# A change to a kernel

A Trainium2 kernel in raw Bass. Each change is traced through the code before it is run; then its result is given, and at the end why.

## The inputs

From the reference program:

~~~python
kernel_name = 'mk_conv_seq_d1_conv_nchw256_6c61c6'
~~~

The reference program's inputs, by name, type and shape:

~~~text
x: float32 [8, 256, 96, 96]
L0_conv_qkv_w: float32 [768, 256]
L0_conv_qkv_b: float32 [768]
L0_conv_proj_w: float32 [256, 256]
L0_conv_proj_b: float32 [256]
L0_conv_lpe_w: float32 [256, 1, 3, 3]
L0_conv_lpe_b: float32 [256]
L0_conv_lpe_scale: float32 [1]
L0_conv_rpb_table: float32 [529, 8]
L0_conv_ec_w: float32 [1, 1, 3, 3]
L0_conv_bn1_g: float32 [1]
L0_conv_bn1_b: float32 [1]
L0_conv_nl_w: float32 [1, 1]
L0_conv_nl_b: float32 [1]
L0_conv_fr_w: float32 [256, 256, 1, 1]
L0_conv_bn2_g: float32 [256]
L0_conv_bn2_b: float32 [256]
~~~

## The kernel

This version passes the check below. Parts that the changes do not touch are left out, as marked.

~~~python
import math
from contextlib import ExitStack
import numpy as np
import concourse.bass as bass
from concourse import mybir
from concourse.alu_op_type import AluOpType as ALU
ACT = mybir.ActivationFunctionType
AX = mybir.AxisListType
F32 = mybir.dt.float32
U32 = mybir.dt.uint32
C, H, W = 256, 96, 96
HEADS, WS, HD = 8, 12, 32
L = WS * WS
HL = L // 2
CT = C // 128
HG = 4
LC = 5
QN = 2 * L + 16
NS = H // WS
NP = W // (2 * WS)
NT = NP * 4
SW = WS * W
SCALE = HD ** -0.5
NCH = C // 4
NG = H // 4
HW = H * W
BIG = 3.0e38
# ... lines 28 to 52 left out
def build(nc, a, out, B):
    NSTRIP = B * NS
    yscr = nc.dram_tensor("y_scratch", [B, C, HW], F32, kind="Internal").ap()
    bscr = nc.dram_tensor("bias_scratch", [L, HEADS, L], F32, kind="Internal").ap()
    x = a["x"]
    with ExitStack() as ctx:
        def sb(name, shape):
            return ctx.enter_context(nc.sbuf_tensor(name, shape, F32))
        def sem(name):
            return ctx.enter_context(nc.semaphore(name))
        wqkv = sb("wqkv", [128, CT, 3 * C])
# ... lines 64 to 81 left out
        AH = sb("AH", [128, C * 96])
        xs = [sb(f"xs{i}", [128, CT, WS + 2, W]) for i in range(2)]
        WORKN = 17544
        work = sb("work", [128, WORKN])
        used = {}
        def carve(phase, *shape):
            n = int(np.prod(shape))
            at = used.get(phase, 0)
            used[phase] = at + n
            assert at + n <= WORKN, (phase, at + n)
            v = work[:, at:at + n]
            names = "abcd"[:len(shape)]
            return v if len(shape) == 1 else v.rearrange(
                f"p ({' '.join(names)}) -> p {' '.join(names)}", **dict(zip(names[1:], shape[1:])))
        A = AH[0:96, :].rearrange("p (c h) -> p c h", h=96)
        xw = [carve("a", CT, QN) for _ in range(2)]
        q_sb = [carve("a", CT, QN) for _ in range(2)]
        k_sb = [carve("a", CT, 2 * L) for _ in range(2)]
        v_sb = [carve("a", 2, 2, C) for _ in range(2)]
        qbd = [carve("a", LC, HG, 32) for _ in range(2)]
        sp = [carve("a", LC, L) for _ in range(4)]
        pt = [carve("a", LC, 2, 128) for _ in range(2)]
        ostrip = carve("a", CT, WS, W)
        lpe = carve("a", CT, WS, W)
        mn = [carve("a", LC) for _ in range(4)]
        den = [carve("a", LC) for _ in range(4)]
        rden = [carve("a", LC) for _ in range(4)]
        mrow = carve("a", WS)
        rowt = [carve("a", C) for _ in range(2)]
# ... lines 111 to 116 left out
        ys = [carve("f", CT, 384) for _ in range(2)]
        stats = carve("f", CT, NG, 6)
        ag = carve("f", CT, 2)
        xg = [carve("n", 16, 96) for _ in range(8)]
# ... lines 121 to 130 left out
        cmap = carve("n", B, 96)
        le = carve("n", B, 96)
        sc = carve("n", 32)
        st6 = carve("n", B, 6)
        accb = carve("n", B)
        ngb = carve("n", B)
        ones = carve("n", 96)
        ones96 = carve("n", 96)
        NB1 = A[:, 0:128, :]
        NF = AH[:, 128 * 96:128 * 96 + 96 * 96].rearrange("p (k l) -> p k l", l=96)
        ps = ctx.enter_context(nc.psum_tensor("ps", [128, 8, 512], F32))
        psS = [ps[:, 0:2, :], ps[:, 2:4, :]]
        psT = [4, 5]
        psO, psM = 6, 7
        S = {n: sem(n) for n in (
            "consts_in taps_in setup_vec setup_pool bias_rows bias_in "
            "n_st1 n_b1 n_st2 n_f n_chain n_r n_e n_free n_erow n_emt n_et n_ec "
            "m_band m_conv m_cmap m_chain m_mean_in m_mean m_var_in m_var m_sqrt_in m_sqrt m_ab m_le m_pool "
            "m_ng m_sig m_done "
            "xs_in0 xs_in1 xw_ready piece piece_out qbd_ready scores sb_ready exp_done rden_ready norm_done "
            "ptrans pt_a pt_d av o_out lpe_step row_ps row_mask a_row mrow_ready image_done "
            "f1 b1_ready f2 abs_ready tg_ready gate_ready g_ready i1 h_ready xc_in0 xc_in1 zps z_ready yps y_ready "
            "stat y_out0 y_out1 agg_step "
            "bnf_step bnf_sqrt_in bnf_sqrt bnf_ready").split()}
        n_x = [sem(f"n_x{i}") for i in range(8)]
        f_in = [sem(f"f_in{i}") for i in range(8)]
        f_gelu = [sem(f"f_gelu{i}") for i in range(8)]
        f_out = [sem(f"f_out{i}") for i in range(8)]
        fb = [AH[:, 2304 * i:2304 * (i + 1)] for i in range(8)]
        NCONST, NTAPS, NBIAS = 15, 6, 4 * LC
        def bc(v, n):
            return v.rearrange("(a n) -> a n", a=1).broadcast_to([n, v.shape[0]])
        def wait_apart(eng, *waits):
            values = [v if isinstance(v, int) else eng.snap(v) for _, v in waits]
            for value in values:
                eng.compute_val(value)
            eng.wait_ge(S["consts_in"], 16 * NCONST)
            for (which, _), value in zip(waits, values):
                eng.wait_ge(which, value)
        def pieces_at(t, last):
            p, k = (t + 1) // 4 + 1, (t + 1) % 4
            return [6 * p + 2 * k, 6 * p + 2 * k + 1] if k < 3 and not (last and p >= NP) else []
        def each_strip(eng, strip):
            with eng.Fori(0, NS - 1) as s:
                strip(s, False)
            strip(NS - 1, True)
        def each_strip_by_parity(eng, strip):
            with eng.Fori(0, NS // 2 - 1) as i:
                strip(i * 2, 0, False)
                strip(i * 2 + 1, 1, False)
            strip(NS - 2, 0, False)
            strip(NS - 1, 1, True)
        block = ctx.enter_context(nc.Block())
        @block.sync
        def _(sy):
# ... lines 186 to 198 left out
            ):
                sy.dma_start(dst, src).then_inc(S["consts_in"], 16)
            for dst, src in ((taps[0:96], a["ec_w"]), (sc[0:96, 0:1], a["bn1_g"]), (sc[0:96, 1:2], a["bn1_b"]),
                             (sc[0:96, 2:3], a["nl_w"]), (sc[0:96, 3:4], a["nl_b"]), (sc[0:96, 4:5], a["lpe_scale"])):
                sy.dma_start(dst, bc(src, 96)).then_inc(S["taps_in"], 16)
            def load_units(b, first):
                for ct in range(CT):
                    u = b * CT + ct
                    for g in range(8):
                        if not first or ct:
                            sy.wait_ge(S["n_st1"], u * 32 + 4 * (g + 1) - 32)
                        sy.dma_start(xg[g][0:96],
                                     x[bass.ds(b, 1), ct * 128 + 16 * g:ct * 128 + 16 * g + 16]
                                     .rearrange("b c h w -> h (b c) w")).then_inc(n_x[g], 16)
# ... lines 213 to 216 left out
            def load_strip(b, s, par, where):
                xi = x[bass.ds(b, 1)].rearrange("b (t p) h w -> p (b t) h w", p=128)
                rows = [(0, s * WS - 1, 1), (1, s * WS, WS), (WS + 1, s * WS + WS, 1)]
                for at, r0, n in rows:
                    if (where == "top" and at == 0) or (where == "bottom" and at == WS + 1):
                        src = a["c_zero"].rearrange("p (t h w) -> p t h w", t=CT, h=1)
                        n = 1
                    else:
                        src = xi[:, :, bass.ds(r0, n), :]
                    sy.dma_start(xs[par][:, :, at:at + n, :], src).then_inc(S[f"xs_in{par}"], 16)
            def after_strip(b, s):
                n = b * NS + s
                wait_apart(sy, (S["xw_ready"], n * NP - NP), (S["lpe_step"], n * 18 - 18))
            load_strip(0, 0, 0, "top")
            load_strip(0, 1, 1, "inner")
            sy.wait_ge(S["m_done"], 1)
            def image(b, last):
                with sy.Fori(1, NS // 2 - 1) as i:
# ... lines 235 to 237 left out
                for par, where in enumerate(("inner", "bottom")):
                    after_strip(b, NS - 2 + par)
                    load_strip(b, NS - 2 + par, par, where)
                wait_apart(sy, (S["image_done"], b * 4 + 4))
                if not last:
                    load_strip(b + 1, 0, 0, "top")
                    load_strip(b + 1, 1, 1, "inner")
                xi = x[bass.ds(b, 1)].rearrange("b (t p) h w -> p (b t) (h w)", p=128)
                yi = yscr[bass.ds(b, 1)].rearrange("b (t p) n -> p (b t) n", p=128)
                def load_x(g, par):
                    sy.dma_start(xc[par], xi[:, :, bass.ds(g * 384, 384)]).then_inc(S[f"xc_in{par}"], 16)
                def store_y(g, par):
                    wait_apart(sy, (S["y_ready"], b * NG + g + 1))
                    sy.dma_start(yi[:, :, bass.ds(g * 384, 384)], ys[par]).then_inc(S[f"y_out{par}"], 16)
                load_x(0, 0)
                load_x(1, 1)
                with sy.Fori(0, NG // 2 - 1) as i:
                    for par in range(2):
                        store_y(i * 2 + par, par)
                        load_x(i * 2 + 2 + par, par)
                for par in range(2):
                    store_y(NG - 2 + par, par)
                wait_apart(sy, *[(S[f"y_out{par}"], b * (NG * 8) + NG * 8) for par in range(2)],
                           (S["agg_step"], b * 7 + 7))
            if B > 1:
                with sy.Fori(0, B - 1) as b:
                    image(b, False)
            image(B - 1, True)
            def load_f(b, first):
                yi = yscr[bass.ds(b, 1)].rearrange("b (t p) n -> p (b t) n", p=128)
                for k in range(8):
                    if not first:
                        sy.wait_ge(f_out[k], b * 16)
                    sy.dma_start(fb[k], yi[:, k // 4, 2304 * (k % 4):2304 * (k % 4 + 1)]).then_inc(f_in[k], 16)
            load_f(0, True)
            if B > 1:
                with sy.Fori(1, B) as b:
                    load_f(b, False)
        @block.gpsimd
        def _(g):
            g.memset(negbias[:], 0.0).then_inc(S["setup_pool"], 1)
            g.memset(emap, 0.0).then_inc(S["setup_pool"], 1)
            g.memset(ones, 1.0).then_inc(S["setup_pool"], 1)
            g.memset(ones96[0:96], 1.0 / 96).then_inc(S["setup_pool"], 1)
            g.memset(tick[:, 3:4], 0.0).then_inc(S["setup_pool"], 1)
            g.memset(tick[:, 0:1], 0.0).then_inc(S["n_free"], 1)
            g.wait_ge(S["setup_pool"], 5)
            tab = a["rpb_rev"]
            def sum_rows(u):
                wait_apart(g, (S["n_erow"], u + 1))
                for j in range(4):
                    g.dma_start(emt[24 * j:24 * j + 24, :], erows[32 * j:32 * j + 1, :]
                                .rearrange("p (k l) -> p k l", l=96)).then_inc(S["n_emt"], 16)
            def bias_rows(r):
                with g.Fori(0, WS) as c:
                    g.dma_start(bscr[bass.ds(r * WS + c, 1)].rearrange("a h (y x) -> (a h) y x", y=WS),
                                tab[:, bass.ds(r * -1 + (WS - 1), WS), bass.ds(c * -1 + (WS - 1), WS)]
                                ).then_inc(S["bias_rows"], 16)
            both = min(WS, B * CT)
            with g.Fori(0, both) as u:
                sum_rows(u)
                bias_rows(u)
            if both < WS:
                with g.Fori(both, WS) as r:
                    bias_rows(r)
            g.wait_ge(S["bias_rows"], 16 * L)
            for c in range(LC):
                n = min(32, L - 32 * c)
                for j in range(HG):
                    g.dma_start(negbias[32 * j:32 * j + n, :, c, :],
                                bscr[32 * c:32 * c + n, j:j + HG + 1:HG, :]).then_inc(S["bias_in"], 16)
            if both < B * CT:
                with g.Fori(both, B * CT) as u:
                    sum_rows(u)
            g.wait_ge(S["m_done"], 1)
            for i in range(2):
                g.memset(xw[i][:, :, 2 * L:QN], 0.0).then_inc(S["setup_pool"], 1)
            g.wait_ge(S["setup_pool"], 7)
            with g.Fori(0, B) as b:
                def strip(s, par, last, first=False):
                    n = b * NS + s
                    def windows(p):
                        src = xs[par if p < NP else 1 - par]
                        if p == NP:
                            wait_apart(g, (S[f"xs_in{1 - par}"], (n + par) * 24 + 48))
                        if p >= 2:
                            wait_apart(g, (S["piece"], n * 24 + 6 * (p - 1)))
                        for ct in range(CT):
                            last = g.tensor_copy(
                                xw[p % 2][:, ct, 0:2 * L].rearrange("p (v h w) -> p v h w", v=2, w=WS),
                                src[:, ct, 1:WS + 1, 2 * WS * (p % NP):2 * WS * (p % NP + 1)]
                                .rearrange("p h (v w) -> p v h w", v=2))
                        last.then_inc(S["xw_ready"], 1)
                    def block_diagonal(t):
                        p, v, hg = t // 4, t // 2 % 2, t % 2
                        g.wait_ge(S["piece_out"], n * 24 + 6 * p + hg + 1)
                        if t >= 2:
                            g.wait_ge(S["scores"], n * NT + t - 1)
                        q = q_sb[p % 2][:, hg, L * v:L * v + 32 * LC].rearrange("p (c i) -> p c i", i=32)
                        g.tensor_tensor(qbd[t % 2], q.unsqueeze(2).broadcast_to([128, LC, HG, 32]),
                                        block1[:].unsqueeze(1).broadcast_to([128, LC, HG, 32]),
                                        ALU.mult).then_inc(S["qbd_ready"], 1)
                    def normalise(t):
                        g.wait_ge(S["rden_ready"], n * NT + t + 1)
                        g.tensor_tensor(sp[t % 4], sp[t % 4], rden[t % 4].unsqueeze(2).broadcast_to([128, LC, L]),
                                        ALU.mult).then_inc(S["norm_done"], 1)
                    if first:
                        wait_apart(g, (S["xs_in0"], n * 24 + 48))
                        windows(0)
                        windows(1)
                        for t in range(4):
                            block_diagonal(t)
                        normalise(0)
                        return
                    for t in range(NT):
                        if t % 4 == 1 and not (last and t // 4 + 2 >= NP):
                            windows(t // 4 + 2)
                        if not (last and t + 4 >= NT):
                            block_diagonal(t + 4)
                        if not (last and t + 1 >= NT):
                            normalise(t + 1)
                strip(0, 0, False, first=True)
                each_strip_by_parity(g, strip)
                g.wait_ge(S["norm_done"], b * (NS * NT) + NS * NT)
                g.tensor_tensor(tick[:, 0:1], tick[:, 3:4], tick[:, 3:4], ALU.add).then_inc(S["image_done"], 1)
                wait_apart(g, (S["image_done"], b * 4 + 4))
# ... lines 364 to 369 left out
                for par in range(2):
                    g.wait_ge(S[f"y_out{par}"], b * (NG * 8) + NG * 8)
                g.wait_ge(S["agg_step"], b * 7 + 7)
            with g.Fori(0, B) as b:
# ... lines 374 to 380 left out
        def _(act):
            act.wait_ge(S["consts_in"], 16 * NCONST)
            with act.Fori(0, B * CT) as u:
                for q in range(32):
                    act.wait_ge(S["n_st1"], u * 32 + q + 1)
                    act.activation(NB1[:, 4 * q:4 * q + 4, :],
                                   ps[0:96, q % 3, 0:384].rearrange("p (c k) -> p c k", k=96),
                                   ACT.Copy).then_inc(S["n_b1"], 1)
                for kk in range(24):
                    act.wait_ge(S["n_st2"], u * 24 + kk + 1)
# ... lines 391 to 394 left out
            for b in range(B):
                act.activation(cmap[0:96, b, :], ps[0:96, b // 4, 96 * (b % 4):96 * (b % 4) + 96],
                               ACT.Copy).then_inc(S["m_cmap"], 1)
            act.wait_ge(S["m_sqrt_in"], 1)
            act.activation(sc[0:96, 12:13], sc[0:96, 11:12], ACT.Sqrt).then_inc(S["m_sqrt"], 1)
# ... lines 400 to 406 left out
            act.wait_ge(S["m_le"], B)
            act.activation(le[0:96], le[0:96], ACT.Sigmoid, scale=-1.0, bias=1.0).then_inc(S["m_sig"], 1)
            act.wait_ge(S["m_done"], 1)
            with act.Fori(0, B) as b:
                def strip(s, last, first=False):
                    n = b * NS + s
                    def piece_out(i):
                        p, k = i // 6, i % 6
                        act.wait_ge(S["piece"], n * 24 + i + 1)
                        if k < 2:
                            if p >= 2:
                                act.wait_ge(S["qbd_ready"], n * NT + 4 * (p - 1))
                            o = act.activation(q_sb[p % 2][:, k, :], ps[:, psM, 0:QN], ACT.Identity,
                                               bias=nqb[:, k:k + 1], scale=-SCALE)
                        elif k < 4:
                            if p >= 2:
                                act.wait_ge(S["scores"], n * NT + 4 * (p - 1))
                            o = act.activation(k_sb[p % 2][:, k - 2, :], ps[:, psM, 0:2 * L], ACT.Identity,
                                               bias=qb[:, k:k + 1])
                        else:
                            if p >= 2:
                                act.wait_ge(S["av"], n * NT + 4 * (p - 1))
                            o = act.activation(v_sb[p % 2][0:HL, k - 4],
                                               ps[0:HL, psM, :].rearrange("p (f c) -> p f c", f=2), ACT.Copy)
                        o.then_inc(S["piece_out"], 1)
                    def exps(t):
                        for c in range(LC):
                            act.wait_ge(S["sb_ready"], n * 80 + LC * t + c + 1)
                            o = act.activation(sp[t % 4][:, c, :], sp[t % 4][:, c, :], ACT.Exp, scale=-1.0,
                                               bias=mn[t % 4][:, c:c + 1], accum_out=den[t % 4][:, c:c + 1])
                        o.then_inc(S["exp_done"], 1)
                    def pt_out(t):
                        act.wait_ge(S["ptrans"], n * 48 + 3 * t + 1)
                        if t >= 2:
                            act.wait_ge(S["av"], n * NT + t - 1)
                        act.activation(pt[t % 2][0:HL, 0:2].rearrange("p c f i -> p (c f i)"),
                                       ps[0:HL, psT[3 * t % 2], :], ACT.Copy).then_inc(S["pt_a"], 1)
                    def o_out(t):
                        p, v, hg = t // 4, t // 2 % 2, t % 2
                        w0 = 2 * WS * p + WS * v
                        act.wait_ge(S["av"], n * NT + t + 1)
                        act.activation(ostrip[:, hg, :, w0:w0 + WS],
                                       ps[:, psO, 0:L].rearrange("p (h w) -> p h w", w=WS), ACT.Identity,
                                       bias=qb[:, 4 + hg:5 + hg]).then_inc(S["o_out"], 1)
                    if first:
                        for i in range(6):
                            piece_out(i)
                        exps(0)
                        exps(1)
                        piece_out(6)
                        piece_out(7)
                        return
                    for t in range(NT):
                        if t >= 2:
                            o_out(t - 2)
                        if not (last and t + 2 >= NT):
                            exps(t + 2)
                        made = pieces_at(t, last)
                        for i in made[:-1]:
                            piece_out(i)
                        pt_out(t)
                        for i in made[-1:]:
                            piece_out(i)
                    o_out(NT - 2)
                    o_out(NT - 1)
                strip(0, False, first=True)
                each_strip(act, strip)
                act.wait_ge(S["o_out"], b * (NS * NT) + NS * NT)
                act.activation(tick[:, 1:2], tick[:, 3:4], ACT.Copy).then_inc(S["image_done"], 1)
                act.wait_ge(S["image_done"], b * 4 + 4)
                def b1_out(q, par):
                    act.wait_ge(S["f1"], b * NCH + q + 1)
                    act.activation(b1[par][0:96], ps[0:96, par, 0:388].rearrange("p (c l) -> p c l", l=97),
                                   ACT.Copy).then_inc(S["b1_ready"], 1)
                def gate(q, par):
                    act.wait_ge(S["tg_ready"], b * NCH + q + 1)
                    act.activation(tg[par][0:96], tg[par][0:96], ACT.Sigmoid, scale=5.0).then_inc(S["gate_ready"], 1)
                def h_out(q, par):
                    act.wait_ge(S["i1"], b * NCH + q + 1)
                    act.activation(A[:, bass.ds(q * 4, 4), :],
                                   ps[0:96, 4 + par, 0:384].rearrange("p (c h) -> p c h", h=96),
                                   ACT.Copy).then_inc(S["h_ready"], 1)
                b1_out(0, 0)
                b1_out(1, 1)
# ... lines 491 to 504 left out
                def y_out(g_, par, free):
                    act.wait_ge(S["yps"], b * NG + g_ + 1)
                    if free:
                        act.wait_ge(S[f"y_out{par}"], b * (NG * 8) + (g_ - par) * 8)
                    act.activation(ys[par], ps[:, 4 + 2 * par:6 + 2 * par, 0:384], ACT.Copy).then_inc(S["y_ready"], 1)
                for par in range(2):
                    y_out(par, par, False)
# ... lines 512 to 514 left out
                for par in range(2):
                    act.wait_ge(S[f"y_out{par}"], b * (NG * 8) + NG * 8)
                act.wait_ge(S["agg_step"], b * 7 + 7)
            act.wait_ge(S["bnf_sqrt_in"], 1)
# ... lines 519 to 526 left out
        def _(v):
            v.wait_ge(S["consts_in"], 16 * NCONST)
            v.tensor_scalar(nqb[:], qb[:, 0:CT], -SCALE, None, ALU.mult).then_inc(S["setup_vec"], 1)
            v.wait_ge(S["setup_pool"], 5)
            with v.Fori(0, B) as b:
                for ct in range(CT):
# ... lines 533 to 540 left out
                    v.tensor_reduce(mx[:, 0:1], mm[:, 0, :], AX.X, ALU.max).then_inc(S["n_chain"], 1)
                    v.tensor_reduce(mx[:, 1:2], mm[:, 1, :], AX.X, ALU.min).then_inc(S["n_chain"], 1)
                    v.wait_ge(S["n_chain"], base + 2)
                    v.tensor_scalar(mx[:, 2:3], mx[:, 0:1], 1e-6, None, ALU.add).then_inc(S["n_chain"], 1)
# ... lines 545 to 567 left out
            def link(ins):
                m[0] += 1
                ins.then_inc(S["m_chain"], 1)
                v.wait_ge(S["m_chain"], m[0])
# ... lines 572 to 609 left out
            with v.Fori(0, B) as b:
                def strip(s, par, last, first=False):
                    n = b * NS + s
                    def scores_out(t):
                        waits = [(S["scores"], n * NT + t + 1)]
                        if t >= 4:
                            waits.append((S["ptrans"], n * 48 + 3 * (t - 3)))
                        wait_apart(v, *waits)
                        for c in range(LC):
                            v.tensor_tensor_reduce(
                                out=sp[t % 4][:, c, :], in0=psS[t % 2][:, c // 3, L * (c % 3):L * (c % 3) + L],
                                in1=negbias[:, t % 2, c, :], scale=1.0, scalar=BIG, op0=ALU.add, op1=ALU.min,
                                accum_out=mn[t % 4][:, c:c + 1]).then_inc(S["sb_ready"], 1)
                    def recip(t):
                        v.wait_ge(S["exp_done"], n * NT + t + 1)
                        v.reciprocal(rden[t % 4], den[t % 4]).then_inc(S["rden_ready"], 1)
                    def pt_out(t):
                        for un in (1, 2):
                            v.wait_ge(S["ptrans"], n * 48 + 3 * t + un + 1)
                            if un == 1 and t >= 2:
                                v.wait_ge(S["av"], n * NT + t - 1)
                            w = 512 if un == 1 else 256
                            v.tensor_copy(pt[t % 2][0:HL, 2 * un:2 * un + w // 256].rearrange("p c f i -> p (c f i)"),
                                          ps[0:HL, psT[(3 * t + un) % 2], 0:w]).then_inc(S["pt_d"], 1)
                    taps_order = [4, 0, 1, 2, 3, 5, 6, 7, 8]
                    def lpe_step(k):
                        ct, tap = k % 2, taps_order[k // 2]
                        dy, dx = tap // 3, tap % 3
                        if k == 0:
                            v.wait_ge(S[f"xs_in{par}"], (n - par) * 24 + 48)
                        if tap == 4:
                            v.tensor_scalar(lpe[:, ct], xs[par][:, ct, 1:WS + 1, :], lw[:, ct, 4:5], lb[:, ct:ct + 1],
                                            ALU.mult, ALU.add).then_inc(S["lpe_step"], 1)
                            return
                        v.wait_ge(S["lpe_step"], n * 18 + k - 1)
                        w0, w1 = max(0, 1 - dx), min(W, W + 1 - dx)
                        v.scalar_tensor_tensor(lpe[:, ct, :, w0:w1], xs[par][:, ct, dy:dy + WS, w0 + dx - 1:w1 + dx - 1],
                                               lw[:, ct, tap:tap + 1], lpe[:, ct, :, w0:w1],
                                               ALU.mult, ALU.add).then_inc(S["lpe_step"], 1)
# ... lines 649 to 679 left out
                def centre(q, par):
                    v.wait_ge(S["f2"], b * NCH + q + 1)
                    v.tensor_copy(msb[par][0:96], ps[0:96, 2 + par, 384:388])
                    v.tensor_scalar(tg[par][0:96].rearrange("p c l -> p (c l)").bitcast(U32),
                                    ps[0:96, 2 + par, 0:384].bitcast(U32), 0x7FFFFFFF, None,
                                    ALU.bitwise_and).then_inc(S["abs_ready"], 1)
                def gated(q, par):
                    v.wait_ge(S["gate_ready"], b * NCH + q + 1)
                    v.tensor_tensor(gs[par][0:96], ps[0:96, 2 + par, 0:384].rearrange("p (c l) -> p c l", l=96),
                                    tg[par][0:96], ALU.mult).then_inc(S["g_ready"], 1)
# ... lines 690 to 698 left out
                def z_out(g_, par):
                    v.wait_ge(S[f"xc_in{par}"], b * (NG * 8) + (g_ - par) * 8 + 16)
                    v.wait_ge(S["zps"], b * NG + g_ + 1)
                    v.tensor_tensor(zs[par], ps[:, 2 * par:2 * par + 2, 0:384], xc[par], ALU.add).then_inc(S["z_ready"], 1)
                def y_stats(g_, par):
                    v.wait_ge(S["y_ready"], b * NG + g_ + 1)
                    for ct in range(CT):
                        last = v.bn_stats(stats[:, ct, bass.ds(g_, 1), :].rearrange("p g s -> p (g s)"), ys[par][:, ct, :])
                    last.then_inc(S["stat"], 1)
# ... lines 708 to 714 left out
                y_stats(NG - 1, 1)
                wait_apart(v, (S["stat"], b * NG + NG))
                base = b * 7
                for ct in range(CT):
# ... lines 719 to 726 left out
                for par in range(2):
                    v.wait_ge(S[f"y_out{par}"], b * (NG * 8) + NG * 8)
                v.wait_ge(S["agg_step"], base + 7)
            f = [0]
            def flink(ins):
                f[0] += 1
                ins.then_inc(S["bnf_step"], 1)
                v.wait_ge(S["bnf_step"], f[0])
# ... lines 735 to 744 left out
        def _(pe):
            def mmul(o, l, r, start=True, stop=True):
                return nc.tensor.matmul(o, l, r, start=start, stop=stop)
            pe.wait_ge(S["consts_in"], 16 * NCONST)
            pe.wait_ge(S["setup_pool"], 5)
            with pe.Fori(0, B * CT) as u:
                for q in range(32):
# ... lines 752 to 790 left out
            pe.wait_ge(S["m_mean_in"], 1)
            mmul(ps[0:96, 2, 0:1], ones96[0:96], sc[0:96, 7:8]).then_inc(S["m_mean"], 1)
            pe.wait_ge(S["m_var_in"], 1)
            mmul(ps[0:96, 3, 0:1], ones96[0:96], sc[0:96, 10:11]).then_inc(S["m_var"], 1)
            pe.wait_ge(S["m_le"], B)
            mmul(ps[0:96, 4, 0:B], ones96[0:96], accb[0:96]).then_inc(S["m_pool"], 1)
            pe.wait_ge(S["m_done"], 1)
            pe.wait_ge(S["setup_vec"], 2)
            with pe.Fori(0, B) as b:
                def strip(s, last, first=False):
                    n = b * NS + s
                    def piece(i):
                        p, k = i // 6, i % 6
                        if k == 0:
                            pe.wait_ge(S["xw_ready"], n * NP + p + 1)
                        if i:
                            pe.wait_ge(S["piece_out"], n * 24 + i)
                        xp = xw[p % 2]
                        if k < 4:
                            w = QN if k < 2 else 2 * L
                            for kt in range(CT):
                                last = mmul(ps[:, psM, 0:w], wqkv[:, kt, 128 * k:128 * k + 128], xp[:, kt, 0:w],
                                            start=kt == 0, stop=kt == CT - 1)
                        else:
                            for f in range(2):
                                t0 = L * (k - 4) + HL * f
                                for kt in range(CT):
                                    last = mmul(ps[0:HL, psM, C * f:C * f + C], xp[:, kt, t0:t0 + HL],
                                                wqkv[:, kt, 2 * C:3 * C], start=kt == 0, stop=kt == CT - 1)
                        last.then_inc(S["piece"], 1)
                    def score(t):
                        p, v, hg = t // 4, t // 2 % 2, t % 2
                        pe.wait_ge(S["qbd_ready"], n * NT + t + 1)
                        pe.wait_ge(S["piece_out"], n * 24 + 6 * p + 3 + hg)
                        if t >= 2:
                            pe.wait_ge(S["sb_ready"], n * 80 + LC * (t - 1))
                        for c in range(LC):
                            last = mmul(psS[t % 2][:, c // 3, L * (c % 3):L * (c % 3) + L],
                                        qbd[t % 2][:, c].rearrange("p j i -> p (j i)"),
                                        k_sb[p % 2][:, hg, L * v:L * v + L])
                        last.then_inc(S["scores"], 1)
                    def transposes(t):
                        pe.wait_ge(S["norm_done"], n * NT + t + 1)
                        for un in range(3):
                            g = 3 * t + un
                            if g >= 2:
                                t0, u0 = (g - 2) // 3, (g - 2) % 3
                                if u0 == 0:
                                    pe.wait_ge(S["pt_a"], n * NT + t0 + 1)
                                else:
                                    pe.wait_ge(S["pt_d"], n * 2 * NT + 2 * t0 + u0)
                            for c in range(2 * un, min(2 * un + 2, LC)):
                                for f in range(2):
                                    at = ((c % 2) * 2 + f) * 128
                                    last = nc.tensor.transpose(ps[0:HL, psT[g % 2], at:at + 128],
                                                               sp[t % 4][:, c, HL * f:HL * f + HL], eye[:])
                            last.then_inc(S["ptrans"], 1)
                    def attend(t):
                        p, v, hg = t // 4, t // 2 % 2, t % 2
                        pe.wait_ge(S["pt_a"], n * NT + t + 1)
                        pe.wait_ge(S["pt_d"], n * 2 * NT + 2 * t + 2)
                        pe.wait_ge(S["piece_out"], n * 24 + 6 * p + 5 + v)
                        if t >= 1:
                            pe.wait_ge(S["o_out"], n * NT + t)
                        for f in range(2):
                            for j in range(HG):
                                ch = 128 * hg + 32 * j
                                last = mmul(ps[32 * j:32 * j + 32, psO, 0:32 * LC],
                                            v_sb[p % 2][0:HL, v, f, ch:ch + 32],
                                            pt[t % 2][0:HL, :, f, 32 * j:32 * j + 32], start=f == 0, stop=f == 1)
                        last.then_inc(S["av"], 1)
                    if first:
                        for i in range(6):
                            piece(i)
                        for t in range(3):
                            score(t)
                        piece(6)
                        piece(7)
                        return
                    for t in range(NT):
                        if not (last and t + 3 >= NT):
                            score(t + 3)
                        made = pieces_at(t, last)
                        for i in made[:-1]:
                            piece(i)
                        transposes(t)
                        for i in made[-1:]:
                            piece(i)
                        if t >= 1:
                            attend(t - 1)
                    attend(NT - 1)
                    if not last:
                        pe.wait_ge(S["sb_ready"], n * 80 + LC * (NT + 3))
                    pe.wait_ge(S["o_out"], n * NT + NT)
                    pe.wait_ge(S["lpe_step"], n * 18 + 18)
                    for r in range(WS):
                        if r >= 4:
                            pe.wait_ge(S["a_row"], n * WS + r - 3)
                        for ct in range(CT):
                            nc.tensor.transpose(ps[0:96, r % 4, C + 128 * ct:C + 128 * ct + 128], lpe[:, ct, r, :], eye[:])
                        for ct in range(CT):
                            last = mmul(ps[0:96, r % 4, 0:C], ostrip[:, ct, r, :], wproj[:, ct, :],
                                        start=ct == 0, stop=ct == CT - 1)
                        last.then_inc(S["row_ps"], 1)
                    pe.wait_ge(S["a_row"], n * WS + WS)
                strip(0, False, first=True)
                each_strip(pe, strip)
                mmul(ps[0:96, psM, 0:1], eye[:, 0:96], eye[:, 0:1]).then_inc(S["image_done"], 1)
                pe.wait_ge(S["image_done"], b * 4 + 4)
                def f1(q):
                    if q >= 2:
                        pe.wait_ge(S["b1_ready"], b * NCH + q - 1)
                    for i in range(4):
                        last = mmul(ps[0:96, q % 2, 97 * i:97 * i + 97], A[:, 4 * q + i, :], dct[:])
                    last.then_inc(S["f1"], 1)
                def f2(q):
                    pe.wait_ge(S["b1_ready"], b * NCH + q + 1)
                    if q >= 2:
                        pe.wait_ge(S["g_ready"], b * NCH + q - 1)
                    mmul(ps[0:96, 2 + q % 2, 0:384], dct[:, 0:96], b1[q % 2][0:96, :, 0:96])
                    mmul(ps[0:96, 2 + q % 2, 384:388], meanm[:], b1[q % 2][0:96, :, 96]).then_inc(S["f2"], 1)
                def i1(q):
                    pe.wait_ge(S["g_ready"], b * NCH + q + 1)
                    if q >= 2:
                        pe.wait_ge(S["h_ready"], b * NCH + q - 1)
                    for i in range(4):
                        last = mmul(ps[0:96, 4 + q % 2, 96 * i:96 * i + 96], gs[q % 2][0:96, i, :], inv[:])
                    last.then_inc(S["i1"], 1)
# ... lines 919 to 930 left out
                def zrows(g):
                    if g >= 2:
                        pe.wait_ge(S["z_ready"], b * NG + g - 1)
                    for ct in range(CT):
                        for i in range(4):
                            last = mmul(ps[:, 2 * (g % 2) + ct, 96 * i:96 * i + 96],
                                        A[:, 128 * ct:128 * ct + 128, 4 * g + i], inv[:])
                    last.then_inc(S["zps"], 1)
                def yrows(g):
                    pe.wait_ge(S["z_ready"], b * NG + g + 1)
                    if g >= 2:
                        pe.wait_ge(S["y_ready"], b * NG + g - 1)
                    for mt in range(CT):
                        for kt in range(CT):
                            last = mmul(ps[:, 4 + 2 * (g % 2) + mt, 0:384], wfr[:, kt, 128 * mt:128 * mt + 128],
                                        zs[g % 2][:, kt, :], start=kt == 0, stop=kt == CT - 1)
                    last.then_inc(S["yps"], 1)
# ... lines 948 to 952 left out
                for par in range(2):
                    pe.wait_ge(S[f"y_out{par}"], b * (NG * 8) + NG * 8)
                pe.wait_ge(S["agg_step"], b * 7 + 7)
_NAMES = ("x", "wqkvT", "wprojT", "wfrT", "qkv_b", "proj_b", "lpe_w", "lpe_b", "lpe_scale", "rpb_rev", "ec_w",
# ... lines 957 to 970 left out
def kernel(**inputs):
    import concourse.bacc as _bacc
    from concourse.bass_utils import run_bass_kernel_spmd as _run
    arrays = lay_out(inputs)
    B = arrays["x"].shape[0]
    nc = _bacc.Bacc("TRN2", target_bir_lowering=False, num_devices=1)
    aps = {k: nc.dram_tensor(f"in_{k}", v.shape, mybir.dt.from_np(v.dtype), kind="ExternalInput").ap()
           for k, v in arrays.items()}
    out = nc.dram_tensor("out_0", (B, C, HW), F32, kind="ExternalOutput").ap()
    build(nc, aps, out, B)
    r = _run(nc, [{f"in_{k}": v for k, v in arrays.items()}], core_ids=[0])
    return r.results[0]["out_0"].reshape(B, C, H, W)
~~~

## The check

Each version is built for the chip and then run in the instruction-level simulator with its race detector on. The run must end, and the outputs must be finite and agree with the reference within bounds. A version can fail by a data race, a semaphore race, a deadlock, NaN or inf, wrong values, a read of memory that it has not written, or a refusal by the build. The simulator fills memory that was never written with NaN and refuses most reads of bytes that still belong to an earlier tile.

## Change 1, to the kernel above

~~~diff
--- before.py
+++ after.py
@@ -140,8 +140,9 @@
         NF = AH[:, 128 * 96:128 * 96 + 96 * 96].rearrange("p (k l) -> p k l", l=96)
         ps = ctx.enter_context(nc.psum_tensor("ps", [128, 8, 512], F32))
         psS = [ps[:, 0:2, :], ps[:, 2:4, :]]
-        psT = [4, 5]
-        psO, psM = 6, 7
+        psT = [4, 5, 6]
+        psO = ps[:, 3, 2 * L:2 * L + 32 * LC]
+        psM = 7
         S = {n: sem(n) for n in (
             "consts_in taps_in setup_vec setup_pool bias_rows bias_in "
             "n_st1 n_b1 n_st2 n_f n_chain n_r n_e n_free n_erow n_emt n_et n_ec "
@@ -440,13 +441,13 @@
                         if t >= 2:
                             act.wait_ge(S["av"], n * NT + t - 1)
                         act.activation(pt[t % 2][0:HL, 0:2].rearrange("p c f i -> p (c f i)"),
-                                       ps[0:HL, psT[3 * t % 2], :], ACT.Copy).then_inc(S["pt_a"], 1)
+                                       ps[0:HL, psT[0], :], ACT.Copy).then_inc(S["pt_a"], 1)
                     def o_out(t):
                         p, v, hg = t // 4, t // 2 % 2, t % 2
                         w0 = 2 * WS * p + WS * v
                         act.wait_ge(S["av"], n * NT + t + 1)
                         act.activation(ostrip[:, hg, :, w0:w0 + WS],
-                                       ps[:, psO, 0:L].rearrange("p (h w) -> p h w", w=WS), ACT.Identity,
+                                       psO[:, 0:L].rearrange("p (h w) -> p h w", w=WS), ACT.Identity,
                                        bias=qb[:, 4 + hg:5 + hg]).then_inc(S["o_out"], 1)
                     if first:
                         for i in range(6):
@@ -459,11 +460,11 @@
                     for t in range(NT):
                         if t >= 2:
                             o_out(t - 2)
-                        if not (last and t + 2 >= NT):
-                            exps(t + 2)
                         made = pieces_at(t, last)
                         for i in made[:-1]:
                             piece_out(i)
+                        if not (last and t + 2 >= NT):
+                            exps(t + 2)
                         pt_out(t)
                         for i in made[-1:]:
                             piece_out(i)
@@ -630,7 +631,7 @@
                                 v.wait_ge(S["av"], n * NT + t - 1)
                             w = 512 if un == 1 else 256
                             v.tensor_copy(pt[t % 2][0:HL, 2 * un:2 * un + w // 256].rearrange("p c f i -> p (c f i)"),
-                                          ps[0:HL, psT[(3 * t + un) % 2], 0:w]).then_inc(S["pt_d"], 1)
+                                          ps[0:HL, psT[un], 0:w]).then_inc(S["pt_d"], 1)
                     taps_order = [4, 0, 1, 2, 3, 5, 6, 7, 8]
                     def lpe_step(k):
                         ct, tap = k % 2, taps_order[k // 2]
@@ -832,17 +833,15 @@
                     def transposes(t):
                         pe.wait_ge(S["norm_done"], n * NT + t + 1)
                         for un in range(3):
-                            g = 3 * t + un
-                            if g >= 2:
-                                t0, u0 = (g - 2) // 3, (g - 2) % 3
-                                if u0 == 0:
-                                    pe.wait_ge(S["pt_a"], n * NT + t0 + 1)
+                            if t >= 1:
+                                if un == 0:
+                                    pe.wait_ge(S["pt_a"], n * NT + t)
                                 else:
-                                    pe.wait_ge(S["pt_d"], n * 2 * NT + 2 * t0 + u0)
+                                    pe.wait_ge(S["pt_d"], n * 2 * NT + 2 * (t - 1) + un)
                             for c in range(2 * un, min(2 * un + 2, LC)):
                                 for f in range(2):
                                     at = ((c % 2) * 2 + f) * 128
-                                    last = nc.tensor.transpose(ps[0:HL, psT[g % 2], at:at + 128],
+                                    last = nc.tensor.transpose(ps[0:HL, psT[un], at:at + 128],
                                                                sp[t % 4][:, c, HL * f:HL * f + HL], eye[:])
                             last.then_inc(S["ptrans"], 1)
                     def attend(t):
@@ -855,7 +854,7 @@
                         for f in range(2):
                             for j in range(HG):
                                 ch = 128 * hg + 32 * j
-                                last = mmul(ps[32 * j:32 * j + 32, psO, 0:32 * LC],
+                                last = mmul(psO[32 * j:32 * j + 32, :],
                                             v_sb[p % 2][0:HL, v, f, ch:ch + 32],
                                             pt[t % 2][0:HL, :, f, 32 * j:32 * j + 32], start=f == 0, stop=f == 1)
                         last.then_inc(S["av"], 1)
@@ -868,11 +867,11 @@
                         piece(7)
                         return
                     for t in range(NT):
-                        if not (last and t + 3 >= NT):
-                            score(t + 3)
                         made = pieces_at(t, last)
                         for i in made[:-1]:
                             piece(i)
+                        if not (last and t + 3 >= NT):
+                            score(t + 3)
                         transposes(t)
                         for i in made[-1:]:
                             piece(i)
~~~

### Trace

1. The diff, hunk by hunk.
 - PSUM map: `psT` grows to banks 4, 5, 6. `psO` becomes a view of bank 3. With L=144 and LC=5 it covers columns 288 to 447. `psM` stays at 7.
 - ACT `pt_out` reads `psT[0]`.
 - ACT `o_out` reads `psO[:, 0:L]`, bank 3 columns 288 to 431.
 - ACT loop: `exps(t + 2)` moves behind `piece_out` of `made[:-1]`.
 - DVE `pt_out` reads `psT[un]`, banks 5 and 6.
 - PE `transposes`: unit un writes bank 4+un and waits on `pt_a` or `pt_d` of tile t-1.
 - PE `attend` writes `psO[32j:32j+32, :]`, semaphore `av`.
 - PE loop: `score(t + 3)` moves behind `piece` of `made[:-1]`.

2. Shapes. 288+160=448 floats is within the 512 of a bank. The four outputs start at partitions 0, 32, 64 and 96, so each lands in its own quadrant. The ACT view of 144 columns splits into 12 by 12. TensorE writes PSUM and ScalarE reads it, so the operands are legal. Columns 288 to 447 are disjoint from the scores: c=3 uses 0 to 143 of bank 3 and c=4 uses 144 to 287.

3. Do the written-bits break in the shared bank? `attend` issues f=0 for j=0..3 with `start=True`, then f=1 for j=0..3 without start. Each start clears bank 3 only in quadrant j, and no other quadrant's partial sum is hit. `score` matmuls start and stop singly over 128 partitions, and none is issued between f=0 and f=1, since both run in PE program order. A later `score` clears bits but not data, so a finished attend result survives until ACT reads it. The values hold.

4. Transposes. For t=0 there are no `pt_a` or `pt_d` waits. All units of the preceding strip were read: its `attend(15)` waited `pt_a` n*16+16 and `pt_d` n*32+32, and `attend` is ahead on PE. For t=1, un=0 waits `pt_a` 1 (ACT read bank 4 for tile 0). un=1 waits `pt_d` 2*0+1=1 and un=2 waits 2, which are DVE's two increments for tile 0, in order. For t=15 these are 15, 29 and 30. Bank 6 is read by DVE with w=256, and unit 2 holds only c=4, so two 128-column halves are written. Every count matches.

5. Bank 6 elsewhere. `yps` uses 4+2*(g%2)+mt, thus 4 to 7, only after `image_done`. The printed final waits on `norm_done` and `o_out` and PE's row phase stand before that. Nothing is left from the strips.

6. Does the new issue order deadlock? At t=3, `made`=[12,13]. `piece(12)` waits `xw_ready` 3, made by Pool `windows(2)` at its t=1, and `piece_out` 12, made on ACT at t=1. Neither needs `score(6)`. At t=5, `piece_out(16)` waits `av` 4, which is `attend(3)`, the end of PE iteration 4. That needs `o_out` 3, i.e. `o_out(2)` at the start of ACT iteration 4, and tile 3's copies. None depends on `exps(7)`, which is now behind it. `transposes(5)` waits `norm_done` 6, fed by `exps(5)` on ACT at t=3. At t=13, `piece_out(28)` waits `av` 12, `attend(11)`, issued in iteration 12. Part of the DVE strip order is left out, but these two moves close no cycle in the printed waits.

7. Row phase: r=3 writes bank 3 fully. Before it stand `sb_ready` n*80+95 (next strip's first three scores consumed), `o_out` n*16+16, and afterwards `a_row` n*12+12 precedes the next strip's `attend(0)`. Bank 3 is clean there.

8. Is anything ordering the two users of bank 3 inside the tile loop? The bank is now touched by `score` of odd t (PE write), `scores_out` of odd t (DVE read), `attend` of every t (PE write) and `o_out` of every t (ACT read).
 Take PE t=4. At the end of t=3 PE ran `attend(2)`, raising `av` to 3 (n=0). ACT at t=4 begins with `o_out(2)`, waiting `av` 3, then reads bank 3 columns 288 to 431 on all quadrants. PE meanwhile runs `piece(14)`, waiting `piece_out` 14 (piece 13, finished on ACT at its t=3, before `o_out(2)`). Then comes `score(7)` into `psS[1]`. Its waits are `qbd_ready` 8, `piece_out` 6+3+1=10 and `sb_ready` 5*6=30. None follows `o_out(2)`. The c=3,4 matmuls of `score(7)` write bank 3 while ACT may be reading it. The guard `pe.wait_ge(S["o_out"], n * NT + t)` stands only in `attend`.

9. Is there a second pair? After `score(7)`, DVE `scores_out(7)` reads bank 3 columns 0 to 287 for c=3,4. PE goes on to `transposes(4)`, `piece(15)` and `attend(3)`. `attend(3)` waits `pt_a` 4, `pt_d` 8, `piece_out` 6*0+5+1=6 and `o_out` 3. No `sb_ready` for tile 7 is among them, so the write to bank 3 can meet the DVE read unless hidden DVE order places `scores_out(7)` before `pt_out(3)`. That is impossible by itself to rely on: `scores_out(7)` waits `ptrans` 12, which is all of `transposes(3)`. It could precede only by making `pt_out(3)` wait for `score(7)`. Yet `transposes(4)` follows `score(7)`, so that order remains conceivable; the hidden lines decide this pair. A third pair, ACT `o_out(2)` with DVE `scores_out(5)` or `scores_out(7)`, likewise has no printed wait between its members.

10. Disjoint columns do not help. The Trainium skill's PSUM page says two engines on the same bank and the same 32-partition quadrant collide whatever the address, with reads against reads included, and asks for a semaphore guard by bank. `score` covers partitions 0 to 127 and `o_out` reads all 128, so every quadrant is shared. Before the change bank 6 belonged to the attend result alone and this pairing did not exist.

11. Weighing. Arithmetic, written-bits, transpose counts and progress all hold, and no byte is overwritten early. The one open fault is bank 3: `o_out` on ACT against odd `score` on PE, unordered from the printed lines, repeated each strip. The forecast is a PSUM bank conflict reported as a race. The remaining doubt is whether the detector judges by bank or only by bytes; by bytes alone the version would pass.

Verdict before the run: it fails with a data race (chance of passing: 30 in 100).

### Result

The version failed with a data race.

~~~text
PsumBankConflict: PSUM bank conflict (core 0): Activation READ(ps) and the earlier PE WRITE(ps) both use PSUM bank 3, partitions 0-31, and nothing orders them: the earlier instruction is PE instruction #4075 and engine Activation is only synchronized with PE instructions through #4070.
Prior Instruction I-6779 :  PE Matmult out=[dt.float32@ps_set+1680:[[4096, 128], [1, 144]]] in=[dt.float32@work_set+3296:[[17544, 128], [1, 144]], dt.float32@work_set+6784:[[17544, 128], [1, 128]]] start_tensor_calc=True stop_tensor_calc=True tile_size=(128, 128) tile_position=(0, 0)  update:S[scores]++1
Current Instruction I-2062 : ACT Activation wait:S[av]>=R[Activation_tmp_2059] out=[dt.float32@work_set+12352:[[17544, 128], [96, 12], [1, 12]]] in=[dt.float32@ps_set+1824:[[4096, 128], [1, 144]], dt.float32@qb_set+4:[[6, 128], [1, 1]], 1, 0] func=ActivationFunctionType.Identity  update:S[o_out]++1
~~~

## Trying a fix

Step 8 found it. The PE write at `ps+1680` is bank 3, c=4 of an odd `score`; the Activation read at `ps+1824` is `o_out` at column 288. Activation is synchronized only through PE #4070, not #4075. Step 9's `scores_out` pairs need ordering too.

~~~diff
--- before.py
+++ after.py
@@ -826,4 +826,6 @@
                         if t >= 2:
                             pe.wait_ge(S["sb_ready"], n * 80 + LC * (t - 1))
+                        if t >= 5 and t % 2:
+                            pe.wait_ge(S["o_out"], n * NT + t - 4)
                         for c in range(LC):
                             last = mmul(psS[t % 2][:, c // 3, L * (c % 3):L * (c % 3) + L],
@@ -877,4 +879,5 @@
                             piece(i)
                         if t >= 1:
+                            pe.wait_ge(S["sb_ready"], n * 80 + LC * min(t // 2 * 2 + 4, NT if last else NT + 3))
                             attend(t - 1)
                     attend(NT - 1)
~~~

Odd `score(t)` now waits until every attend result issued before it, through tile t-5, is read. Each attend waits until DVE has read the latest odd score, which also orders the two readers. The cap `NT` keeps the last strip from waiting for absent scores. The printed waits close no cycle, but DVE's left-out loop order could: `scores_out(t + 3)` likely stands in its iteration t. That is the main doubt. Chance of passing: 85 in 100.

The patched version passed the check.

The pass confirms that the added order satisfies the detector and that the waits cause no deadlock; it was not run on a chip. The patch cures the fault and keeps the shared bank, but gives up the overlap of `attend` with DVE's drain of an odd score. "Step 9's `scores_out` pairs need ordering too" is false for tile 5, which `exps(5)` already orders. The new `attend` wait was not tested alone, and its safety rested on a guess at DVE's left-out order.

## Why change 1 failed

Two engines on one bank and quadrant need an order even at disjoint columns. The Trainium skill's PSUM page says the chip raises `PSUM_COLLISION` and returns wrong read data when they overlap, so a chip is exposed too. Before the change the attend result had bank 6 to itself among the strip's tiles, and the `o_out` wait in `attend` was guard enough.

The trace in hindsight. The forecast was right, by the real cause. Step 8 decided it: its `score(7)` against `o_out(2)` is the pattern of the reported pair, whose addresses fit `score(5)` and `o_out(0)`, two tiles earlier.

Step 9 is false in one part: `o_out(2)` with "`scores_out(5)` or `scores_out(7)`, likewise has no printed wait". For tile 5, ACT runs `exps(5)` in its iteration 3, waiting `sb_ready` up to 5*5+5=30, before `o_out(2)`.

Step 9's pair `scores_out(7)` with `attend(3)` rested on the left-out DVE loop, and no run reported it. The patched version orders it: before `attend(3)`, in iteration 4, PE waits `sb_ready` 5*8=40.

Step 11's "one open fault" is too few. From the printed lines `o_out(2)` against `scores_out(7)` was open as well; the patch orders it, since `score(7)` now waits `o_out` 3.

The failing run settles step 11's doubt: the detector judges by bank and partitions, not by bytes alone, as columns 144 to 287 and 288 to 431 are disjoint.

To carry over. When a PSUM result moves into a bank that another stream uses, list every engine's access to that bank and find the wait between each cross-engine pair that shares a 32-partition quadrant of it, including a later producer issued before the old result is drained; disjoint columns order nothing.
